# A change to a kernel

A Trainium2 kernel in raw Bass. Each change is traced through the code before it is run; then its result is given, and at the end why.

## The kernel

This version passes the check below. Parts that the changes do not touch are left out, as marked.

~~~python
from contextlib import ExitStack
import numpy as np
import concourse.bass as bass
from concourse import mybir
P = 128
B, S, S2, D = 8, 256, 512, 128
NTILE = B * S // P
QT = S // P
KT = S2 // P
CHUNK = 512
NCHUNK = B * S // CHUNK
HEADS = 16
BIG = 2.0 ** 100
# ... lines 14 to 16 left out
I32 = mybir.dt.int32
U8 = mybir.dt.uint8
# ... lines 19 to 22 left out
class Phase:
# ... lines 24 to 31 left out
    def sb(self, name, shape, dt=F32):
        return self.stack.enter_context(self.nc.sbuf_tensor(f"{self.name}_{name}", shape, dt))
    def ps(self, name, shape, dt=F32):
        return self.stack.enter_context(self.nc.psum_tensor(f"{self.name}_{name}", shape, dt))
    def sem(self, name):
        handle = self.nc.alloc_semaphore(f"{self.name}_{name}")
        Phase.used.append(handle)
        return handle
# ... lines 40 to 44 left out
    def block(self):
        return self.nc.Block(no_gpsimd_drain=True)
class Resident:
    pass
# ... lines 49 to 55 left out
            def _(sp):
                sp.dma_start(raw_gates[:, 0:4], io["g_xattn"].partition_broadcast(P)).then_inc(gates_in, 16)
                sp.dma_start(raw_gates[:, 4:8], io["g_ffn"].partition_broadcast(P)).then_inc(gates_in, 16)
                sp.dma_start(res.ident[:], io["c_ident"]).then_inc(loaded, 16)
                sp.dma_start(res.X[:], io["x"].rearrange("(t p) d -> p t d", p=P)).then_inc(loaded, 16)
                sp.wait_ge(loaded, 32)
            @block.scalar
            def _(act):
                act.wait_ge(gates_in, 32)
                act.activation(res.gates[:], raw_gates[:], ACT.Tanh).then_inc(gates_done, 1)
                act.wait_ge(gates_done, 1)
            @block.vector
            def _(dve):
                dve.memset(res.ones[:], 1.0).then_inc(ones_done, 1)
                dve.memset(res.onesb[:], 1.0).then_inc(ones_done, 1)
                dve.wait_ge(loaded, 32)
                dve.tensor_copy(res.identb[:], res.ident[:]).then_inc(cast_done, 1)
                dve.wait_ge(cast_done, 1)
                dve.wait_ge(ones_done, 2)
def norm_phase(nc, io, res, name, transposed=True):
    with Phase(nc, name) as ph:
# ... lines 77 to 86 left out
        xn_done, turned, copied = ph.sem("xn_done"), ph.sem("turned"), ph.sem("copied")
# ... lines 88 to 113 left out
            def _(act):
                act.wait_ge(var_done, 1)
                act.activation(std[:], var_eps[:], ACT.Sqrt).then_inc(std_done, 1)
                if transposed:
                    for c in range(NCHUNK):
                        act.wait_ge(turned, c + 1)
                        act.copy(res.xnT[:, c * CHUNK:(c + 1) * CHUNK], psT[c % 2][:]).then_inc(copied, 1)
                    act.wait_ge(copied, NCHUNK)
            @block.tensor
            def _(pe):
                if transposed:
                    for c in range(NCHUNK):
                        if c >= 2:
                            pe.wait_ge(copied, c - 1)
                        for k in range(4):
                            t = 4 * c + k
                            pe.wait_ge(xn_done, t + 1)
                            last = pe.transpose(psT[c % 2][:, k * P:(k + 1) * P], res.xn[:, t, :], res.ident[:])
                        last.then_inc(turned, 1)
def store_phase(nc, io, res):
    with Phase(nc, "store") as ph:
        stored = ph.sem("stored")
        with ph.block() as block:
            @block.sync
            def _(sp):
                sp.dma_start(io["out"].rearrange("(t p) d -> p t d", p=P), res.X[:]).then_inc(stored, 16)
                sp.wait_ge(stored, 16)
# ... lines 141 to 143 left out
def layer0_attention(nc, io, res):
    scale = 1.0 / float(np.sqrt(L0_E))
    with Phase(nc, "a0") as ph:
        Q = ph.sb("Q", [P, NTILE, D])
# ... lines 148 to 160 stand in the diff
        bkv = ph.sb("bkv", [P, 2, 2 * D])
        psQ = [ph.ps(f"psQ{i}", [P, CHUNK]) for i in range(2)]
        psKV = [ph.ps(f"psKV{i}", [P, 2, 2 * D]) for i in range(2)]
        w_in, ctx_in = ph.sem("w_in"), [ph.sem(f"ctx_in{i}") for i in range(4)]
        q_ready, kv_ready, q_out, kv_out = ph.sem("q_ready"), ph.sem("kv_ready"), ph.sem("q_out"), ph.sem("kv_out")
        n_w = 7
        with ph.block() as block:
            @block.sync
            def _(sp):
                sp.dma_start(wq[:], io["L0_WqT"]).then_inc(w_in, 16)
                sp.dma_start(wkv[:, 0:D], io["L0_WkT"]).then_inc(w_in, 16)
                sp.dma_start(wkv[:, D:2 * D], io["L0_WvT"]).then_inc(w_in, 16)
                sp.dma_start(bq[:], io["L0_bq"].partition_broadcast(P)).then_inc(w_in, 16)
                for j, name in enumerate(("L0_bk", "L0_bv")):
                    for two in range(2):
                        if j == 1 and two == 1:
                            continue
                        sp.dma_start(bkv[:, two, j * D:(j + 1) * D], io[name].partition_broadcast(P)).then_inc(w_in, 16)
                sp.dma_start(bkv[:, 1, D:2 * D], io["L0_bv"].partition_broadcast(P)).then_inc(ctx_in[0], 16)
# ... lines 180 to 182 left out
            def _(pe):
                pe.wait_ge(w_in, 16 * n_w)
                for t in range(NTILE):
                    if t % 4 == 0:
                        pe.wait_ge(ctx_in[t // 4], 32 if t == 0 else 16)
# ... lines 188 to 190 left out
                    pe.matmul(psQ[t % 2][:, 0:D], res.xnT[:, t * P:(t + 1) * P], wq[:], start=True, stop=True).then_inc(q_ready, 1)
                    for two in range(2):
                        last = pe.matmul(psKV[t % 2][:, two, :], ctxT[:, t, :, two], wkv[:], start=True, stop=True)
                    last.then_inc(kv_ready, 1)
            @block.vector
            def _(dve):
                dve.wait_ge(w_in, 16 * n_w)
                dve.wait_ge(ctx_in[0], 32)
                for t in range(NTILE):
                    dve.wait_ge(q_ready, t + 1)
                    dve.tensor_tensor(Q[:, t, :], psQ[t % 2][:, 0:D], bq[:], ALU.add).then_inc(q_out, 1)
# ... lines 202 to 208 stand in the diff
        m0 = [ph.sb(f"m0_{i}", full) for i in range(2)]
        sc = [ph.sb(f"sc_{i}", full) for i in range(2)]
        ex = [ph.sb(f"ex_{i}", full) for i in range(2)]
# ... lines 212 to 215 left out
        den = ph.sb("den", [P, rows])
        rec = ph.sb("rec", [P, rows])
        osum = ph.sb("osum", [P, 2, rows])
# ... lines 219 to 224 stand in the diff
        def kv_of(M, t, e):
            v = M[:, bass.ds(t, 1), :, :].rearrange("p o c (s h e) -> p e o h (c s)", h=L0_HEADS, e=L0_E)
            return v[:, e, :, :, :].to_broadcast(full)
        def flat(a):
            return a[:].rearrange("p l h s -> p (l h) s")
        with ph.block() as block:
            @block.gpsimd
            def _(pool):
                def products(t, b):
                    pool.tensor_tensor(m0[b][:], q_of(t, 0), kv_of(K, t, 0), ALU.mult).then_inc(m0_done, 1)
                def subtract(t, b):
                    pool.wait_ge(max_done, t + 1)
                    pool.tensor_tensor(flat(sc[b]), flat(sc[b]), mx[b][:].unsqueeze(2).to_broadcast([P, rows, L0_KEYS]),
                                       ALU.subtract).then_inc(sub_done, 1)
                def weighted(t, b):
                    pool.wait_ge(exp_done, t + 1)
                    pool.tensor_tensor(pv0[b][:], ex[b][:], kv_of(V, t, 0), ALU.mult).then_inc(pv0_done, 1)
# ... lines 242 to 249 left out
                subtract(0, 0)
                with pool.Fori(0, (NTILE - 2) // 2) as i:
                    for k in range(2):
# ... lines 253 to 264 stand in the diff
                    dve.tensor_tensor(m1[:], q_of(t, 1), kv_of(K, t, 1), ALU.mult).then_inc(m1_done, 1)
                    dve.wait_ge(m0_done, t + 1)
                    dve.wait_ge(m1_done, t + 1)
                    if not first:
                        dve.wait_ge(exp_done, t - 1)
                    dve.tensor_tensor(sc[b][:], m0[b][:], m1[:], ALU.add).then_inc(add_done, 1)
                    dve.wait_ge(add_done, t + 1)
                    dve.tensor_reduce(mx[b][:], flat(sc[b]), AX.X, ALU.max).then_inc(max_done, 1)
                def back(t, b):
                    dve.wait_ge(exp_done, t + 1)
                    dve.tensor_reduce(den[:], flat(ex[b]), AX.X, ALU.add).then_inc(den_done, 1)
                    dve.tensor_tensor(pv1[:], ex[b][:], kv_of(V, t, 1), ALU.mult).then_inc(pv1_done, 1)
# ... lines 277 to 296 left out
def project_out(nc, io, res, ph, O, wo_name, bo_name, gate):
    wo = ph.sb("wo", [P, D])
    bo = ph.sb("bo", [1, D])
    OT = [ph.sb(f"OT{i}", [P, CHUNK]) for i in range(2)]
    psT = [ph.ps(f"psT{i}", [P, CHUNK]) for i in range(2)]
    psY = [ph.ps(f"psY{i}", [P, CHUNK]) for i in range(2)]
    w_in, turned, copied, projected, added = (ph.sem(n) for n in ("w_in", "turned", "copied", "projected", "added"))
    with ph.block() as block:
        @block.sync
        def _(sp):
            sp.dma_start(wo[:], io[wo_name]).then_inc(w_in, 16)
            sp.dma_start(bo[:], io[bo_name].unsqueeze(0)).then_inc(w_in, 16)
# ... lines 309 to 330 left out
        def _(act):
            for c in range(NCHUNK):
                act.wait_ge(turned, c + 1)
                if c >= 2:
                    act.wait_ge(projected, c - 1)
                act.copy(OT[c % 2][:], psT[c % 2][:]).then_inc(copied, 1)
        @block.vector
        def _(dve):
            for c in range(NCHUNK):
                dve.wait_ge(projected, c + 1)
                x = res.X[:, 4 * c:4 * c + 4, :].rearrange("p t d -> p (t d)")
                dve.scalar_tensor_tensor(x, psY[c % 2][:], gate, x, ALU.mult, ALU.add).then_inc(added, 1)
            dve.wait_ge(added, NCHUNK)
def experts(nc, io, res, name, E, H, act_fn, weights, biases, out_bias, combine, gate_done=None):
# ... lines 345 to 347 left out
    with Phase(nc, name) as ph:
# ... lines 349 to 355 left out
        psY = [ph.ps(f"psY{i}", [P, 4, D]) for i in range(2)]
        w_in = [ph.sem(f"w_in{i}") for i in range(2)]
# ... lines 358 to 360 left out
        with ph.block() as block:
            @block.sync
            def _(sp):
                def load(e, b):
                    ds = bass.ds(e, 1)
# ... lines 366 to 456 left out
def route(nc, io, res, name, E, top_k, w_name, b_name, finish):
    EP = max(E, 8)
    with Phase(nc, name) as ph:
# ... lines 460 to 471 left out
        w_in, logits, biased, topped, shifted, exped, summed, inverted, normed = (
            ph.sem(n) for n in ("w_in", "logits", "biased", "topped", "shifted", "exped", "summed", "inverted", "normed"))
# ... lines 474 to 477 left out
            def _(sp):
                sp.dma_start(wg[:], io[w_name]).then_inc(w_in, 16)
                sp.dma_start(iota[:], io["c_iota"][0:E].partition_broadcast(P)).then_inc(w_in, 16)
                if b_name:
                    sp.dma_start(bg[:], io[b_name].partition_broadcast(P)).then_inc(w_in, 16)
            @block.tensor
            def _(pe):
                pe.wait_ge(w_in, 48 if b_name else 32)
                for t in range(NTILE):
                    last = pe.matmul(psL[:, t, :], res.xnT[:, t * P:(t + 1) * P], wg[:], start=True, stop=True)
                last.then_inc(logits, 1)
            @block.scalar
            def _(act):
                act.wait_ge(shifted, 1)
                act.activation(prob[:], prob[:], ACT.Exp).then_inc(exped, 1)
# ... lines 493 to 524 left out
def layer0_experts(nc, io, res):
    E, H, capacity = 8, 512, 256
    wide = [P, NTILE, E]
    with Phase(nc, "f0") as outer:
        combine = outer.sb("combine", [P, E, NTILE])
        def keep_by_capacity(ph, prob, val, onehot):
            tri = ph.sb("tri", [P, P])
# ... lines 532 to 535 left out
            first = ph.sb("first", [P, E])
# ... lines 537 to 542 left out
                def _(sp):
                    sp.dma_start(tri[:], io["c_tri"]).then_inc(tri_in, 16)
                @block.tensor
                def _(pe):
                    pe.wait_ge(tri_in, 16)
                    for k in range(2):
                        pe.matmul(psC[k][:], tri[:], onehot[:, k], start=True, stop=False, skip_group_check=True)
                        for t in range(NTILE - 1):
                            last = pe.matmul(psC[k][:, t + 1:, :], res.ones[:], onehot[:, k, t:t + 1, :].to_broadcast([P, NTILE - 1 - t, E]),
                                             start=False, stop=(t == NTILE - 2), skip_group_check=True)
                        last.then_inc(counted, 1)
                    for t in range(NTILE):
                        last = pe.matmul(psT[:], res.ones[:], onehot[:, 0, t, :], start=(t == 0), stop=(t == NTILE - 1))
                    last.then_inc(counted, 1)
# ... lines 557 to 584 left out
def layer2_experts(nc, io, res):
    E, top_k = 15, 3
    with Phase(nc, "f2") as outer:
        combine = outer.sb("combine", [P, E + 1, NTILE])
        def chosen(ph, prob, val, onehot):
            mask = ph.sb("mask", [P, NTILE, E])
            step = ph.sem("step")
            with ph.block() as block:
                @block.vector
                def _(dve):
                    dve.tensor_copy(combine[:, 0, :], res.gates[:, 6:7].to_broadcast([P, NTILE])).then_inc(step, 1)
                    dve.tensor_tensor(mask[:], onehot[:, 0], onehot[:, 1], ALU.add).then_inc(step, 1)
                    dve.wait_ge(step, 2)
                    dve.tensor_tensor(mask[:], mask[:], onehot[:, 2], ALU.add).then_inc(step, 1)
                    dve.wait_ge(step, 3)
                    dve.scalar_tensor_tensor(combine[:, 1:, :].rearrange("p e t -> p t e"), mask[:], res.gates[:, 6:7], prob[:],
                                             ALU.mult, ALU.mult).then_inc(step, 1)
                    dve.wait_ge(step, 4)
        route(nc, io, res, "f2r", E, top_k, "L2_router_W", "L2_router_b", chosen)
        experts(nc, io, res, "f2e", E + 1, D, ACT.Relu, (io["L2_W1"], io["L2_W2"]), io["L2_b1"], io["L2_b2"], combine)
HEAD_E = D // HEADS
PAIRS = HEADS // 2
PAIR_ROWS = 2 * HEAD_E
COMBOS = ((0, 0), (0, 1), (0, 2), (1, 0), (1, 1), (2, 0))
COMBO_ROWS = len(COMBOS) * PAIR_ROWS
RING = 3
V_COLS = 32
SLOT = HEAD_E + 1
QUAD = 4
# ... lines 614 to 697 stand in the diff
                    dve.tensor_tensor(rest[:], y[n % 2][:], p0, ALU.subtract).then_inc(split, 1)
                    dve.wait_ge(split, 4 * n + 2)
# ... lines 700 to 705 stand in the diff
                    dve.wait_ge(pos_split, 1)
                    dve.tensor_copy(p0, posf[:]).then_inc(pos_split, 1)
                    dve.wait_ge(pos_split, 2)
                    dve.tensor_tensor(posr[:], posf[:], p0, ALU.subtract).then_inc(pos_split, 1)
                    dve.wait_ge(pos_split, 3)
# ... lines 711 to 749 stand in the diff
        max_rest = ph.sb("max_rest", [HALF * QT, P])
        max_parts = [ph.sb(f"max_parts{i}", [HALF * QT, 3, P], BF16) for i in range(2)]
        probs = [ph.sb(f"probs{i}", [P, KT, S]) for i in range(2 * QUAD)]
        OT = ph.sb("OT", [P, 2, S])
        den, rec = ph.sb("den", [P, 4, 4, 2]), ph.sb("rec", [P, 4, 4, 2])
        A = ph.sb("A", [P, QT, D])
        AT = ph.sb("AT", [P, S])
        junk = [ph.sb(f"junk{i}", [P, S2], BF16) for i in range(2)]
        carrier = [ph.sb(f"carrier{i}", [P, 1]) for i in range(2)]
        if cfg.slopes:
# ... lines 760 to 816 stand in the diff
        max_scored, max_read = ph.sem("max_scored"), ph.sem("max_read")
        max_turned, max_split = ph.sem("max_turned"), ph.sem("max_split")
        max_in = [ph.sem(f"max_in{i}") for i in range(2)]
# ... lines 820 to 822 left out
        back_turned, back_copied, projected, added = (ph.sem(n) for n in ("back_turned", "back_copied", "projected", "added"))
# ... lines 824 to 833 left out
        with ph.block() as block:
# ... lines 835 to 1035 left out
            def _(dve):
# ... lines 1037 to 1058 left out
                def split_max(v, half):
                    done = (2 * v + half) * n_split
                    dve.wait_ge(max_turned, 2 * v + half + 1)
                    m, parts = psX[0:HALF * QT, 0:P], max_parts[half]
# ... lines 1063 to 1090 left out
                normalise(B - 1)
                add(B - 1)
                dve.wait_ge(added, B)
WIDE_E = 64
# ... lines 1095 to 1154 stand in the diff
        q_b = [ph.sb(f"q_b{i}", [P, S], BF16) for i in range(4)]
        values = [ph.sb(f"values{i}", [P, KT, WIDE_V]) for i in range(RING)]
        max_row = [ph.sb(f"max_row{i}", [P, HEADS * S], BF16) for i in range(RING)]
        mx = [ph.sb(f"mx{i}", [P, HEADS * QT]) for i in range(RING)]
        max_b = ph.sb("max_b", [HEADS * QT, P], BF16)
        probs = [ph.sb(f"probs{i}", [P, KT, S]) for i in range(4)]
        half_sum = [ph.sb(f"half_sum{i}", [P, 2, S]) for i in range(2)]
        key_sum = [ph.sb(f"key_sum{i}", [P, S]) for i in range(4)]
        rec = ph.sb("rec", [P, S])
        OT = ph.sb("OT", [P, W_PAIRS, S])
# ... lines 1165 to 1168 left out
        psY = ph.ps("psY", [P, CHUNK])
# ... lines 1170 to 1179 left out
        projected, added = ph.sem("projected"), ph.sem("added")
# ... lines 1181 to 1190 left out
        with ph.block() as block:
# ... lines 1192 to 1212 left out
            def _(pool):
                for r in range(RING):
                    pool.memset(max_row[r][:], 0.0).then_inc(zeroed, 1)
                def heads(w, first):
# ... lines 1217 to 1396 left out
def layer1_int8(nc, io, res):
    with Phase(nc, "q1") as ph:
# ... lines 1399 to 1401 left out
        wq = ph.sb("wq", [P, D], BF16)
# ... lines 1403 to 1410 left out
        psY = [ph.ps(f"psY{i}", [P, 4, D]) for i in range(2)]
        w_in, step, w_turned, w_copied = (ph.sem(n) for n in ("w_in", "step", "w_turned", "w_copied"))
        rounded, turned, copied, made, scaled, added = (ph.sem(n) for n in ("rounded", "turned", "copied", "made", "scaled", "added"))
        with ph.block() as block:
            @block.sync
            def _(sp):
                sp.dma_start(wT[:], io["L1_rhsT"]).then_inc(w_in, 16)
# ... lines 1418 to 1480 left out
            def _(act):
                for c in range(NCHUNK):
                    act.wait_ge(turned, c + 1)
                    act.copy(xq[:, c * CHUNK:(c + 1) * CHUNK], psT[c % 2][:]).then_inc(copied, 1)
def layer3_ternary(nc, io, res):
    with Phase(nc, "q3") as ph:
# ... lines 1487 to 1491 left out
        wq = ph.sb("wq", [P, D], BF16)
        bias = ph.sb("bias", [P, D])
# ... lines 1494 to 1499 left out
        psY = [ph.ps(f"psY{i}", [P, 4, D]) for i in range(2)]
        w_in, step, x_reduced, x_turned, x_topped, w_reduced, w_summed = (
            ph.sem(n) for n in ("w_in", "step", "x_reduced", "x_turned", "x_topped", "w_reduced", "w_summed"))
        rounded, ternary, turned, copied, made, scaled, added = (
# ... lines 1504 to 1506 left out
            def _(sp):
                sp.dma_start(w[:], io["L3_wT"]).then_inc(w_in, 16)
                sp.dma_start(bias[:], io["L3_bias"].partition_broadcast(P)).then_inc(w_in, 16)
# ... lines 1510 to 1568 left out
            def _(act):
                for c in range(NCHUNK):
                    act.wait_ge(turned, c + 1)
                    act.copy(xq[:, c * CHUNK:(c + 1) * CHUNK], psT[c % 2][:]).then_inc(copied, 1)
def more_layouts(a, io):
# ... lines 1574 to 1594 left out
    for part in range(3):
# ... lines 1596 to 1603 left out
    io["L1_bv"] = a["L1_xattn_b_value"].reshape(W_PAIRS, P).T
    io["L1_bp"] = a["L1_xattn_b_projection"]
def build(nc, io, stop=99, start=0):
    res = Resident()
    with Phase(nc, "res") as ph:
        res.X = ph.sb("X", [P, NTILE, D])
        res.xn = ph.sb("xn", [P, NTILE, D])
        res.xnT = ph.sb("xnT", [P, NTILE * P])
        res.gates = ph.sb("gates", [P, 8])
        res.ident = ph.sb("ident", [P, P])
# ... lines 1614 to 1619 stand in the diff
            lambda: (norm_phase(nc, io, res, "n1"), layer0_experts(nc, io, res)),
            lambda: (norm_phase(nc, io, res, "n2"), layer1_attention(nc, io, res)),
            lambda: (norm_phase(nc, io, res, "n3", transposed=False), layer1_int8(nc, io, res)),
# ... lines 1623 to 1635 left out
    io = {
        "x": a["x"].reshape(B * S, D),
        "ctxT": np.ascontiguousarray(a["ctx_1024"].reshape(B * S2, D).T),
        "g_xattn": a["g_xattn"], "g_ffn": a["g_ffn"],
        "c_ident": np.eye(P, dtype=np.float32),
    }
# ... lines 1642 to 1656 left out
    io = {n: nc.dram_tensor(f"in_{n}", v.shape, mybir.dt.from_np(v.dtype), kind="ExternalInput").ap() for n, v in arrays.items()}
# ... lines 1658 to 1661 left out
~~~

## The check

Each version is built for the chip and then run in the instruction-level simulator with its race detector on. The run must end, and the outputs must be finite and agree with the reference within bounds. A version can fail by a data race, a semaphore race, a deadlock, NaN or inf, wrong values, a read of memory that it has not written, or a refusal by the build. The simulator fills memory that was never written with NaN and refuses most reads of bytes that still belong to an earlier tile.

## Change 1, to the kernel above

~~~diff
--- before.py
+++ after.py
@@ -148,13 +148,13 @@
         K = ph.sb("K", [P, NTILE, 2, D])
         V = ph.sb("V", [P, NTILE, 2, D])
         O = ph.sb("O", [P, NTILE, D])
-        project_qkv_layer0(nc, io, res, Q, K, V)
-        attend_layer0(nc, Q, K, V, O, scale)
+        ctxT = ph.sb("ctxT", [P, NTILE, P, 2])
+        project_qkv_layer0(nc, io, res, Q, K, V, ctxT)
+        attend_layer0(nc, io, res, Q, K, V, O, ctxT, scale)
         with Phase(nc, "a0o") as po:
             project_out(nc, io, res, po, O, "L0_WoT", "L0_bo", res.gates[:, 0:1])
-def project_qkv_layer0(nc, io, res, Q, K, V):
+def project_qkv_layer0(nc, io, res, Q, K, V, ctxT):
     with Phase(nc, "a0p") as ph:
-        ctxT = ph.sb("ctxT", [P, NTILE, P, 2])
         wq = ph.sb("wq", [P, D])
         wkv = ph.sb("wkv", [P, 2 * D])
         bq = ph.sb("bq", [P, D])
@@ -202,7 +202,9 @@
                     dve.wait_ge(kv_ready, t + 1)
                     dve.tensor_tensor(K[:, t], psKV[t % 2][:, :, 0:D], bkv[:, :, 0:D], ALU.add).then_inc(kv_out, 1)
                     dve.tensor_tensor(V[:, t], psKV[t % 2][:, :, D:2 * D], bkv[:, :, D:2 * D], ALU.add).then_inc(kv_out, 1)
-def attend_layer0(nc, Q, K, V, O, scale):
+def attend_layer0(nc, io, res, Q, K, V, O, ctxT, scale):
+    n_chunks = B * S2 // CHUNK
+    fold_scale = 1.0 / float(np.sqrt(WIDE_E))
     full = [P, L0_GROUPS, L0_HEADS, L0_KEYS]
     rows = L0_GROUPS * L0_HEADS
     with Phase(nc, "a0a") as ph:
@@ -219,6 +221,21 @@
         m0_done, m1_done, add_done, max_done = (ph.sem(n) for n in ("m0_done", "m1_done", "add_done", "max_done"))
         sub_done, exp_done, pv0_done, pv1_done = (ph.sem(n) for n in ("sub_done", "exp_done", "pv0_done", "pv1_done"))
         den_done, rec_done, osum_done, norm_done = (ph.sem(n) for n in ("den_done", "rec_done", "osum_done", "norm_done"))
+        w1q, w1k = ph.sb("w1q", [WIDE_E, HEADS, D]), ph.sb("w1k", [WIDE_E, HEADS, D])
+        b1q, b1v, b1p = ph.sb("b1q", [WIDE_E, HEADS]), ph.sb("b1v", [P, W_PAIRS]), ph.sb("b1p", [1, D])
+        wk = [ph.sb(f"wk{i}", [P, D]) for i in range(2)]
+        bk = ph.sb("bk", [1, D])
+        minus_i = ph.sb("minus_i", [P, P], BF16)
+        parts = [ph.sb(f"parts{i}", [P, 3, CHUNK], BF16) for i in range(2)]
+        psG = [ph.ps(f"psG{i}", [P, 4, D]) for i in range(2)]
+        psB = ph.ps("psB", [P, HEADS])
+        psR = ph.ps("psR", [1, D])
+        psK = [ph.ps(f"psK{i}", [P, CHUNK]) for i in range(2)]
+        w_in, folded, fold_copied = ph.sem("w_in"), ph.sem("folded"), ph.sem("fold_copied")
+        minus_done = ph.sem("minus_done")
+        k_made, k_cut = [ph.sem(f"k_made{i}") for i in range(2)], [ph.sem(f"k_cut{i}") for i in range(2)]
+        k_stored = [ph.sem(f"k_stored{i}") for i in range(2)]
+        n_w = 10
         def q_of(t, e):
             v = Q[:, bass.ds(t, 1), :].rearrange("p o (l h e) -> p (o l) h e", h=L0_HEADS, e=L0_E)
             return v[:, :, :, e:e + 1].to_broadcast(full)
@@ -253,12 +270,86 @@
                         step(2 * i + 1 + k, (1 + k) % 2)
                 step(NTILE - 1, 1, last=True)
                 weighted(NTILE - 1, 1)
+            @block.sync
+            def _(sp):
+                sp.dma_start(w1q[:], io["L1_wq"].rearrange("n e d -> e n d")).then_inc(w_in, 16)
+                sp.dma_start(w1k[:], io["L1_wk"].rearrange("n e d -> e n d")).then_inc(w_in, 16)
+                sp.dma_start(b1q[:], io["L1_bq"]).then_inc(w_in, 16)
+                sp.dma_start(b1v[:], io["L1_bv"]).then_inc(w_in, 16)
+                sp.dma_start(b1p[:], io["L1_bp"]).then_inc(w_in, 16)
+                sp.dma_start(res.wv1[:], io["L1_wv"]).then_inc(w_in, 16)
+                sp.dma_start(res.wo1[:], io["L1_wo"].rearrange("(c p) d -> p c d", p=P)).then_inc(w_in, 16)
+                sp.dma_start(wk[0][:], io["L2_WkT"]).then_inc(w_in, 16)
+                sp.dma_start(wk[1][:], io["L3_WkT"]).then_inc(w_in, 16)
+                sp.dma_start(bk[:], io["L3_bk"].unsqueeze(0)).then_inc(w_in, 16)
+                sp.wait_ge(w_in, 16 * n_w)
+                with sp.Fori(0, n_chunks) as n:
+                    for l in range(2):
+                        sp.wait_ge(k_cut[l], 3 * n + 3)
+                        sp.dma_start(res.keys[l][bass.ds(n, 1)].rearrange("o c f k -> f (o c) k"), parts[l][:]).then_inc(k_stored[l], 16)
+                for l in range(2):
+                    sp.wait_ge(k_stored[l], 16 * n_chunks)
+            @block.tensor
+            def _(pe):
+                def chunk(n, first):
+                    keys = ctxT[:, bass.ds(2 * n, 2)].rearrange("d t n c -> d (t n c)")
+                    for l in range(2):
+                        if not first:
+                            pe.wait_ge(k_cut[l], 3 * n)
+                        last = pe.matmul(psK[l][:], wk[l][:], keys, start=True, stop=False, skip_group_check=True)
+                        if l == 1:
+                            last = pe.matmul(psK[l][:], bk[:], res.ones[0:1, :].unsqueeze(1).to_broadcast([1, CHUNK // P, P]),
+                                             start=False, stop=False, skip_group_check=True)
+                        last.then_inc(k_made[l], 1)
+                    for part in range(2):
+                        for l in range(2):
+                            pe.wait_ge(k_cut[l], 3 * n + part + 1)
+                            pe.matmul(psK[l][:], minus_i[:], parts[l][:, part, :], start=False, stop=(part == 1), skip_group_check=True).then_inc(k_made[l], 1)
+                pe.wait_ge(w_in, 16 * n_w)
+                for n in range(HEADS):
+                    if n % 4 == 0 and n >= 8:
+                        pe.wait_ge(fold_copied, n // 4 - 1)
+                    last = pe.matmul(psG[n // 4 % 2][:, n % 4, :], w1q[:, n, :], w1k[:, n, :], start=True, stop=True)
+                    if n % 4 == 3:
+                        last.then_inc(folded, 1)
+                for n in range(HEADS):
+                    pe.matmul(psB[:, n:n + 1], w1k[:, n, :], b1q[:, n:n + 1], start=True, stop=True)
+                for p in range(W_PAIRS):
+                    pe.matmul(psR[:], b1v[:, p:p + 1], res.wo1[:, p, :], start=(p == 0), stop=False)
+                pe.matmul(psR[:], res.ones[0:1, 0:1], b1p[:], start=False, stop=True).then_inc(folded, 1)
+                pe.wait_ge(minus_done, 1)
+                chunk(0, True)
+                with pe.Fori(1, n_chunks) as n:
+                    chunk(n, False)
             @block.scalar
             def _(act):
-                with act.Fori(0, NTILE // 2) as i:
-                    for b in range(2):
-                        act.wait_ge(sub_done, 2 * i + b + 1)
-                        act.activation(ex[b][:], sc[b][:], ACT.Exp, scale=scale).then_inc(exp_done, 1)
+                def exponential(t, b):
+                    act.wait_ge(sub_done, t + 1)
+                    act.activation(ex[b][:], sc[b][:], ACT.Exp, scale=scale).then_inc(exp_done, 1)
+                def cut(n, part, first):
+                    for l in range(2):
+                        if part == 0 and not first:
+                            act.wait_ge(k_stored[l], 16 * n)
+                        act.wait_ge(k_made[l], 3 * n + part + 1)
+                        act.copy(parts[l][:, part, :], psK[l][:]).then_inc(k_cut[l], 1)
+                act.activation(minus_i[:], res.ident[:], ACT.Identity, scale=-1.0).then_inc(minus_done, 1)
+                exponential(0, 0)
+                for c in range(HEADS // 4):
+                    act.wait_ge(folded, c + 1)
+                    act.activation(res.G[:, 4 * c:4 * c + 4, :], psG[c % 2][:], ACT.Identity, scale=fold_scale).then_inc(fold_copied, 1)
+                act.wait_ge(folded, HEADS // 4 + 1)
+                act.activation(res.q_bias[:], psB[:], ACT.Identity, scale=fold_scale).then_inc(fold_copied, 1)
+                act.copy(res.bias_row1[:], psR[:]).then_inc(fold_copied, 1)
+                exponential(1, 1)
+                for part in range(3):
+                    cut(0, part, True)
+                with act.Fori(1, n_chunks) as i:
+                    exponential(2 * i, 0)
+                    cut(i, 0, False)
+                    cut(i, 1, False)
+                    exponential(2 * i + 1, 1)
+                    cut(i, 2, False)
+                act.wait_ge(fold_copied, HEADS // 4 + 2)
             @block.vector
             def _(dve):
                 def front(t, b, first=False):
@@ -614,84 +705,110 @@
 QUADS = HEADS // QUAD
 HALF = HEADS // 2
 class LayerTwo:
-    name, weights, q_bias = "a2", "L2", False
+    name, weights, keys, q_bias = "a2", "L2", 0, False
     scale = 1.0 / float(np.sqrt(HEAD_E))
     gate, sink, slopes = 2, 1.0, True
 class LayerThree:
-    name, weights, q_bias = "a3", "L3", True
+    name, weights, keys, q_bias = "a3", "L3", 1, True
     scale = float(D) ** -0.5
     gate, sink, slopes = 3, 0.0, False
-def split_and_store(nc, io, res, cfg, qs, ks, ps_scr, bias_row, wo):
-    n_q, n_k = NCHUNK, B * S2 // CHUNK
+def prepare(nc, io, res, cfg, qs, pos_scr, k_op, q_op, values, consts):
+    wo, wv, bias_row = consts.wo, consts.wv, consts.bias_row
     with Phase(nc, cfg.name + "p") as ph:
-        wq, wk = ph.sb("wq", [P, D]), ph.sb("wk", [P, D])
-        bq, bk, bv = ph.sb("bq", [P, 1]), ph.sb("bk", [P, 1]), ph.sb("bv", [P, 1])
-        bqs = ph.sb("bqs", [P, 1])
-        bo = ph.sb("bo", [1, D])
-        ctx = [ph.sb(f"ctx{i}", [P, CHUNK]) for i in range(2)]
+        wq = ph.sb("wq", [P, D])
+        bq, bv, bqs, bo = ph.sb("bq", [P, 1]), ph.sb("bv", [P, 1]), ph.sb("bqs", [P, 1]), ph.sb("bo", [1, D])
         y = [ph.sb(f"y{i}", [P, CHUNK]) for i in range(2)]
         rest = ph.sb("rest", [P, CHUNK])
         parts = [ph.sb(f"parts{i}", [P, 3, CHUNK], BF16) for i in range(2)]
-        pos = ph.sb("pos", [B, S2], I32)
-        posf, posr = ph.sb("posf", [B, S2]), ph.sb("posr", [B, S2])
-        pos_parts = ph.sb("pos_parts", [B, 3, S2], BF16)
+        if cfg.slopes:
+            pos = ph.sb("pos", [B, S2], I32)
+            posf, posr = ph.sb("posf", [B, S2]), ph.sb("posr", [B, S2])
+            pos_parts = ph.sb("pos_parts", [B, 3, S2], BF16)
+            slopes, slopes_b = ph.sb("slopes", [9, HEADS, S]), ph.sb("slopes_b", [9, HEADS, S], BF16)
+        else:
+            tri_i, triT_i, padT_i = ph.sb("tri_i", [P, QT, S2], U8), ph.sb("triT_i", [P, KT, S], U8), ph.sb("padT_i", [P, B, KT], U8)
+            pad_i = ph.sb("pad_i", [P, B, S2], U8)
         psY = [ph.ps(f"psY{i}", [P, CHUNK]) for i in range(2)]
         psB = ph.ps("psB", [1, D])
-        w_in, ctx_in, projected, biased = ph.sem("w_in"), [ph.sem(f"ctx_in{i}") for i in range(2)], ph.sem("projected"), ph.sem("biased")
+        w_in, const_in, projected, biased = ph.sem("w_in"), ph.sem("const_in"), ph.sem("projected"), ph.sem("biased")
         split, pos_split, bias_made, bias_scaled = ph.sem("split"), ph.sem("pos_split"), ph.sem("bias_made"), ph.sem("bias_scaled")
-        stored, row_done = [ph.sem(f"stored{i}") for i in range(2)], ph.sem("row_done")
-        n_w = 3 + 4 * cfg.q_bias + cfg.slopes
+        stored, pos_stored, row_done = [ph.sem(f"stored{i}") for i in range(2)], ph.sem("pos_stored"), ph.sem("row_done")
+        cleared, ones_set, slopes_cut, slopes_in, masks_made, pads_made = (
+            ph.sem(n) for n in ("cleared", "ones_set", "slopes_cut", "slopes_in", "masks_made", "pads_made"))
+        n_w = 3 + 3 * cfg.q_bias
+        n_const = 2 if cfg.slopes else 4
         w = cfg.weights
         with ph.block() as block:
             @block.sync
             def _(sp):
                 sp.dma_start(wq[:], io[w + "_WqT"]).then_inc(w_in, 16)
-                sp.dma_start(wk[:], io[w + "_WkT"]).then_inc(w_in, 16)
                 sp.dma_start(wo[:], io[w + "_WoT"]).then_inc(w_in, 16)
+                sp.dma_start(wv[:], io[w + "_WvT"]).then_inc(w_in, 16)
                 if cfg.q_bias:
-                    for t, b in ((bq, "_bq"), (bk, "_bk"), (bv, "_bv")):
+                    for t, b in ((bq, "_bq"), (bv, "_bv")):
                         sp.dma_start(t[:], io[w + b].unsqueeze(1)).then_inc(w_in, 16)
                     sp.dma_start(bo[:], io[w + "_bo"].unsqueeze(0)).then_inc(w_in, 16)
                 if cfg.slopes:
-                    sp.dma_start(pos[:], io["key_pos"]).then_inc(w_in, 16)
-                for n in range(n_k):
-                    if n >= 2:
-                        sp.wait_ge(projected, n_q + n - 1)
-                    sp.dma_start(ctx[n % 2][:], io["ctxT"][:, n * CHUNK:(n + 1) * CHUNK]).then_inc(ctx_in[n % 2], 16)
+                    sp.dma_start(pos[:], io["key_pos"]).then_inc(const_in, 16)
+                    sp.dma_start(slopes[:], io["c_slopes"]).then_inc(const_in, 16)
+                else:
+                    sp.dma_start(tri_i[:], io["tri"].rearrange("(t p) k -> p t k", p=P)).then_inc(const_in, 16)
+                    sp.dma_start(triT_i[:], io["triT"].rearrange("(t p) q -> p t q", p=P)).then_inc(const_in, 16)
+                    sp.dma_start(padT_i[:], io["padT"]).then_inc(const_in, 16)
+                    sp.dma_start(pad_i[:].rearrange("p b k -> p (b k)"), io["pad"].partition_broadcast(P)).then_inc(const_in, 16)
+                for n in range(NCHUNK):
+                    sp.wait_ge(split, 4 * n + 4)
+                    for b in range(2):
+                        sp.dma_start(qs[2 * n + b].rearrange("c f q -> f c q"), parts[n % 2][:, :, b * S:(b + 1) * S]).then_inc(stored[n % 2], 16)
+                if cfg.slopes:
+                    sp.wait_ge(pos_split, 5)
+                    sp.dma_start(pos_scr, pos_parts[:]).then_inc(pos_stored, 16)
+                    sp.wait_ge(slopes_cut, 1)
+                    sp.wait_ge(cleared, 3 * RING)
+                    for r in range(RING):
+                        sp.dma_start(q_op[r][COMBO_ROWS:COMBO_ROWS + 9], slopes_b[:]).then_inc(slopes_in, 16)
+                    sp.wait_ge(pos_stored, 16)
+                    sp.wait_ge(slopes_in, 16 * RING)
+                for i in range(2):
+                    sp.wait_ge(stored[i], 16 * NCHUNK)
             @block.tensor
             def _(pe):
                 pe.wait_ge(w_in, 16 * n_w)
-                for n in range(n_q + n_k):
+                for n in range(NCHUNK):
                     if n >= 2:
                         pe.wait_ge(biased, n - 1)
-                    if n < n_q:
-                        pe.matmul(psY[n % 2][:], wq[:], res.xnT[:, n * CHUNK:(n + 1) * CHUNK], start=True, stop=True).then_inc(projected, 1)
-                    else:
-                        m = n - n_q
-                        pe.wait_ge(ctx_in[m % 2], 16 * (m // 2 + 1))
-                        pe.matmul(psY[n % 2][:], wk[:], ctx[m % 2][:], start=True, stop=True).then_inc(projected, 1)
+                    pe.matmul(psY[n % 2][:], wq[:], res.xnT[:, n * CHUNK:(n + 1) * CHUNK], start=True, stop=True).then_inc(projected, 1)
                 if cfg.q_bias:
                     pe.matmul(psB[:], bv[:], wo[:], start=True, stop=True).then_inc(bias_made, 1)
             @block.scalar
             def _(act):
                 if cfg.q_bias:
                     act.wait_ge(bias_scaled, 1)
-                for n in range(n_q + n_k):
+                for n in range(NCHUNK):
                     act.wait_ge(projected, n + 1)
                     if n >= 2:
                         act.wait_ge(split, 4 * (n - 1))
-                    is_q = n < n_q
-                    bias = (bqs if is_q else bk)[:] if cfg.q_bias else 0.0
-                    act.activation(y[n % 2][:], psY[n % 2][:], ACT.Identity, bias=bias, scale=cfg.scale if is_q else 1.0).then_inc(biased, 1)
+                    act.activation(y[n % 2][:], psY[n % 2][:], ACT.Identity, bias=bqs[:] if cfg.q_bias else 0.0, scale=cfg.scale).then_inc(biased, 1)
+                act.wait_ge(const_in, 16 * n_const)
+                if cfg.slopes:
+                    act.copy(slopes_b[:], slopes[:]).then_inc(slopes_cut, 1)
+                else:
+                    act.copy(consts.pad[:], pad_i[:]).then_inc(pads_made, 1)
+                    act.copy(consts.padT[:], padT_i[:]).then_inc(pads_made, 1)
+                    act.wait_ge(pads_made, 2)
             @block.vector
             def _(dve):
                 dve.wait_ge(w_in, 16 * n_w)
                 if cfg.q_bias:
                     dve.tensor_scalar(bqs[:], bq[:], cfg.scale, None, ALU.mult).then_inc(bias_scaled, 1)
-                for n in range(n_q + n_k):
+                for r in range(RING):
+                    dve.memset(q_op[r][:], 0.0).then_inc(cleared, 1)
+                    dve.memset(k_op[r][:], 1.0).then_inc(cleared, 1)
+                    dve.memset(values[r][:], 0.0).then_inc(cleared, 1)
+                for n in range(NCHUNK):
                     dve.wait_ge(biased, n + 1)
                     if n >= 2:
-                        dve.wait_ge(stored[n % 2], 32 * (n // 2) if n - 2 < n_q else 32 * (n_q // 2) + 16 * ((n - n_q) // 2))
+                        dve.wait_ge(stored[n % 2], 32 * (n // 2))
                     p0, p1, p2 = (parts[n % 2][:, k, :] for k in range(3))
                     dve.tensor_copy(p0, y[n % 2][:]).then_inc(split, 1)
                     dve.wait_ge(split, 4 * n + 1)
@@ -700,6 +817,7 @@
                     dve.tensor_copy(p1, rest[:]).then_inc(split, 1)
                     dve.wait_ge(split, 4 * n + 3)
                     dve.tensor_tensor(p2, rest[:], p1, ALU.subtract).then_inc(split, 1)
+                dve.wait_ge(const_in, 16 * n_const)
                 if cfg.slopes:
                     p0, p1, p2 = (pos_parts[:, k, :] for k in range(3))
                     dve.tensor_copy(posf[:], pos[:]).then_inc(pos_split, 1)
@@ -711,39 +829,38 @@
                     dve.tensor_copy(p1, posr[:]).then_inc(pos_split, 1)
                     dve.wait_ge(pos_split, 4)
                     dve.tensor_tensor(p2, posr[:], p1, ALU.subtract).then_inc(pos_split, 1)
+                else:
+                    dve.tensor_scalar(consts.tri[:], tri_i[:], BIG, None, ALU.mult).then_inc(masks_made, 1)
+                    dve.tensor_scalar(consts.triT[:], triT_i[:], BIG, None, ALU.mult).then_inc(masks_made, 1)
+                dve.wait_ge(cleared, 3 * RING)
+                for r in range(RING):
+                    for s in range(2):
+                        heads = values[r][:].rearrange("p k (g s j) m -> p (k g) s j m", g=2, s=2)[:, :, s, :, s * SLOT + HEAD_E]
+                        dve.memset(heads, 1.0).then_inc(ones_set, 1)
                 if cfg.q_bias:
                     dve.wait_ge(bias_made, 1)
                     dve.tensor_tensor(bias_row[:], psB[:], bo[:], ALU.add).then_inc(row_done, 1)
                     dve.wait_ge(row_done, 1)
-            @block.gpsimd
-            def _(pool):
-                for n in range(n_q + n_k):
-                    pool.wait_ge(split, 4 * n + 4)
-                    if n < n_q:
-                        for b in range(2):
-                            pool.dma_start(qs[2 * n + b].rearrange("c f q -> f c q"), parts[n % 2][:, :, b * S:(b + 1) * S]).then_inc(stored[n % 2], 16)
-                    else:
-                        pool.dma_start(ks[n - n_q].rearrange("c f k -> f c k"), parts[n % 2][:]).then_inc(stored[n % 2], 16)
-                n_stored = 32 * (n_q // 2) + 16 * (n_k // 2)
-                if cfg.slopes:
-                    pool.wait_ge(pos_split, 5)
-                    pool.dma_start(ps_scr, pos_parts[:]).then_inc(stored[0], 16)
-                pool.wait_ge(stored[0], n_stored + 16 * cfg.slopes)
-                pool.wait_ge(stored[1], n_stored)
+                dve.wait_ge(ones_set, 2 * RING)
+                if not cfg.slopes:
+                    dve.wait_ge(masks_made, 2)
 def narrow_attention(nc, io, res, cfg):
     rows = COMBO_ROWS + (9 if cfg.slopes else 0)
     with Phase(nc, cfg.name) as ph:
         qs = nc.dram_tensor(cfg.name + "_qs", [B, 3, D, S], BF16).ap()
-        ks = nc.dram_tensor(cfg.name + "_ks", [B, 3, D, S2], BF16).ap()
+        ks = res.keys[cfg.keys]
         pos_scr = nc.dram_tensor(cfg.name + "_pos", [B, 3, S2], BF16).ap()
-        wo = ph.sb("wo", [P, D])
-        wv = ph.sb("wv", [P, D])
-        bias_row = ph.sb("bias_row", [1, D])
-        split_and_store(nc, io, res, cfg, qs, ks, pos_scr, bias_row, wo)
+        consts = Resident()
+        wo, wv, bias_row = consts.wo, consts.wv, consts.bias_row = ph.sb("wo", [P, D]), ph.sb("wv", [P, D]), ph.sb("bias_row", [1, D])
+        if not cfg.slopes:
+            tri, triT = consts.tri, consts.triT = ph.sb("tri", [P, QT, S2], BF16), ph.sb("triT", [P, KT, S], BF16)
+            padT = consts.padT = ph.sb("padT", [P, B, KT])
+            pad = consts.pad = ph.sb("pad", [P, B, S2], BF16)
         k_op = [ph.sb(f"k_op{i}", [P, PAIRS, S2], BF16) for i in range(RING)]
         q_op = [ph.sb(f"q_op{i}", [P, HEADS, S], BF16) for i in range(RING)]
         cT = [ph.sb(f"cT{i}", [P, S2]) for i in range(RING)]
         values = [ph.sb(f"values{i}", [P, KT, HEADS, V_COLS]) for i in range(RING)]
+        prepare(nc, io, res, cfg, qs, pos_scr, k_op, q_op, values, consts)
         madd = [ph.sb(f"madd{i}", [P, QT, S2], BF16) for i in range(RING)]
         maddT = [ph.sb(f"maddT{i}", [P, KT, S], BF16) for i in range(RING)]
         mx = [ph.sb(f"mx{i}", [P, HEADS * QT]) for i in range(RING)]
@@ -760,57 +877,11 @@
             mask_i = [ph.sb(f"mask{i}", [P, QT, S2], I32) for i in range(RING)]
             maskT_i = [ph.sb(f"maskT{i}", [P, KT, S], I32) for i in range(RING)]
         else:
-            tri, triT = ph.sb("tri", [P, QT, S2], BF16), ph.sb("triT", [P, KT, S], BF16)
-            padT = ph.sb("padT", [P, B, KT])
             padT_now = [ph.sb(f"padT_now{i}", [P, KT]) for i in range(RING)]
-            pad = ph.sb("pad", [P, B, S2], BF16)
         psM = [ph.ps(f"psM{i}", [P, S2]) for i in range(2)]
         psE = [ph.ps(f"psE{i}", [P, KT, S]) for i in range(2)]
         psO = ph.ps("psO", [P, 2, S])
         psX = ph.ps("psX", [P, CHUNK])
-        with Phase(nc, cfg.name + "c") as pc:
-            const_in, const_done, static_done = pc.sem("const_in"), pc.sem("const_done"), pc.sem("static_done")
-            if cfg.slopes:
-                slopes = pc.sb("slopes", [P, HEADS, S])
-            else:
-                tri_i, triT_i, padT_i = pc.sb("tri_i", [P, QT, S2], U8), pc.sb("triT_i", [P, KT, S], U8), pc.sb("padT_i", [P, B, KT], U8)
-                pad_i = pc.sb("pad_i", [P, B, S2], U8)
-            with pc.block() as block:
-                @block.sync
-                def _(sp):
-                    sp.dma_start(wv[:], io[cfg.weights + "_WvT"]).then_inc(const_in, 16)
-                    if cfg.slopes:
-                        sp.dma_start(slopes[COMBO_ROWS:COMBO_ROWS + 9], io["c_slopes"]).then_inc(const_in, 16)
-                    else:
-                        sp.dma_start(tri_i[:], io["tri"].rearrange("(t p) k -> p t k", p=P)).then_inc(const_in, 16)
-                        sp.dma_start(triT_i[:], io["triT"].rearrange("(t p) q -> p t q", p=P)).then_inc(const_in, 16)
-                        sp.dma_start(padT_i[:], io["padT"]).then_inc(const_in, 16)
-                        sp.dma_start(pad_i[:].rearrange("p b k -> p (b k)"), io["pad"].partition_broadcast(P)).then_inc(const_in, 16)
-                    sp.wait_ge(const_in, 32 if cfg.slopes else 80)
-                @block.gpsimd
-                def _(pool):
-                    for r in range(RING):
-                        pool.memset(k_op[r][:], 1.0).then_inc(static_done, 1)
-                        pool.memset(values[r][:], 0.0).then_inc(static_done, 1)
-                @block.vector
-                def _(dve):
-                    for r in range(RING):
-                        dve.memset(q_op[r][:], 0.0).then_inc(const_done, 1)
-                    dve.wait_ge(const_in, 32 if cfg.slopes else 80)
-                    dve.wait_ge(const_done, RING)
-                    dve.wait_ge(static_done, 2 * RING)
-                    for r in range(RING):
-                        if cfg.slopes:
-                            dve.tensor_copy(q_op[r][COMBO_ROWS:COMBO_ROWS + 9], slopes[COMBO_ROWS:COMBO_ROWS + 9]).then_inc(const_done, 1)
-                        for s in range(2):
-                            heads = values[r][:].rearrange("p k (g s j) m -> p (k g) s j m", g=2, s=2)[:, :, s, :, s * SLOT + HEAD_E]
-                            dve.memset(heads, 1.0).then_inc(const_done, 1)
-                    if not cfg.slopes:
-                        dve.tensor_scalar(tri[:], tri_i[:], BIG, None, ALU.mult).then_inc(const_done, 1)
-                        dve.tensor_scalar(triT[:], triT_i[:], BIG, None, ALU.mult).then_inc(const_done, 1)
-                        dve.tensor_copy(padT[:], padT_i[:]).then_inc(const_done, 1)
-                        dve.tensor_copy(pad[:], pad_i[:]).then_inc(const_done, 1)
-                    dve.wait_ge(const_done, 4 * RING if cfg.slopes else 3 * RING + 4)
         n_loads = 2 * len(COMBOS) + len(COMBOS) + 1 + (3 + 2 if cfg.slopes else 0)
         loaded = [ph.sem(f"loaded{i}") for i in range(RING)]
         masked = ph.sem("masked")
@@ -1095,60 +1166,11 @@
 WIDE_V = HEADS * WIDE_E
 W_PAIRS = HEADS // 2
 VC = WIDE_V // CHUNK
-def fold_weights(nc, io, res, G, q_bias, wv, wo, bias_row):
-    scale = 1.0 / 8.0
-    with Phase(nc, "a1p") as ph:
-        wq, wk = ph.sb("wq", [WIDE_E, HEADS, D]), ph.sb("wk", [WIDE_E, HEADS, D])
-        bq = ph.sb("bq", [WIDE_E, HEADS])
-        bv = ph.sb("bv", [P, W_PAIRS])
-        bp = ph.sb("bp", [1, D])
-        psG = [ph.ps(f"psG{i}", [P, 4, D]) for i in range(2)]
-        psB = ph.ps("psB", [P, HEADS])
-        psR = ph.ps("psR", [1, D])
-        w_in, folded, copied, bias_made, bias_done = (ph.sem(n) for n in ("w_in", "folded", "copied", "bias_made", "bias_done"))
-        with ph.block() as block:
-            @block.sync
-            def _(sp):
-                sp.dma_start(wq[:], io["L1_wq"].rearrange("n e d -> e n d")).then_inc(w_in, 16)
-                sp.dma_start(wk[:], io["L1_wk"].rearrange("n e d -> e n d")).then_inc(w_in, 16)
-                sp.dma_start(bq[:], io["L1_bq"]).then_inc(w_in, 16)
-                sp.dma_start(bv[:], io["L1_bv"]).then_inc(w_in, 16)
-                sp.dma_start(bp[:], io["L1_bp"]).then_inc(w_in, 16)
-                sp.dma_start(wv[:], io["L1_wv"]).then_inc(w_in, 16)
-                sp.dma_start(wo[:], io["L1_wo"].rearrange("(c p) d -> p c d", p=P)).then_inc(w_in, 16)
-            @block.tensor
-            def _(pe):
-                pe.wait_ge(w_in, 16 * 7)
-                for n in range(HEADS):
-                    if n % 4 == 0 and n >= 8:
-                        pe.wait_ge(copied, n // 4 - 1)
-                    last = pe.matmul(psG[n // 4 % 2][:, n % 4, :], wq[:, n, :], wk[:, n, :], start=True, stop=True)
-                    if n % 4 == 3:
-                        last.then_inc(folded, 1)
-                for n in range(HEADS):
-                    pe.matmul(psB[:, n:n + 1], wk[:, n, :], bq[:, n:n + 1], start=True, stop=True)
-                for p in range(W_PAIRS):
-                    last = pe.matmul(psR[:], bv[:, p:p + 1], wo[:, p, :], start=(p == 0), stop=(p == W_PAIRS - 1))
-                last.then_inc(bias_made, 1)
-            @block.vector
-            def _(dve):
-                for c in range(HEADS // 4):
-                    dve.wait_ge(folded, c + 1)
-                    dve.tensor_scalar(G[:, 4 * c:4 * c + 4, :], psG[c % 2][:], scale, None, ALU.mult).then_inc(copied, 1)
-                dve.wait_ge(bias_made, 1)
-                dve.tensor_scalar(q_bias[:], psB[:], scale, None, ALU.mult).then_inc(bias_done, 1)
-                dve.tensor_tensor(bias_row[:], psR[:], bp[:], ALU.add).then_inc(bias_done, 1)
-                dve.wait_ge(bias_done, 2)
 def layer1_attention(nc, io, res):
     halves = 2
     with Phase(nc, "a1") as ph:
         max_scr = nc.dram_tensor("a1_max", [RING, HEADS * QT, P], BF16).ap()
-        G = ph.sb("G", [P, HEADS, D])
-        q_bias = ph.sb("q_bias", [P, HEADS])
-        wv = ph.sb("wv", [P, WIDE_V])
-        wo = ph.sb("wo", [P, W_PAIRS, D])
-        bias_row = ph.sb("bias_row", [1, D])
-        fold_weights(nc, io, res, G, q_bias, wv, wo, bias_row)
+        G, q_bias, wv, wo, bias_row = res.G, res.q_bias, res.wv1, res.wo1, res.bias_row1
         cT = [ph.sb(f"cT{i}", [P, S2]) for i in range(RING)]
         cTb = [ph.sb(f"cTb{i}", [P, S2], BF16) for i in range(RING)]
         q_op = [ph.sb(f"q_op{i}", [P, HEADS, S]) for i in range(RING)]
@@ -1614,6 +1636,12 @@
         res.identb = ph.sb("identb", [P, P], BF16)
         res.ones = ph.sb("ones", [P, P])
         res.onesb = ph.sb("onesb", [P, P], BF16)
+        res.G = ph.sb("G", [P, HEADS, D])
+        res.q_bias = ph.sb("q_bias", [P, HEADS])
+        res.wv1 = ph.sb("wv1", [P, WIDE_V])
+        res.wo1 = ph.sb("wo1", [P, W_PAIRS, D])
+        res.bias_row1 = ph.sb("bias_row1", [1, D])
+        res.keys = [nc.dram_tensor(f"keys{i}", [B, 3, D, S2], BF16).ap() for i in (2, 3)]
         load_phase(nc, io, res)
         steps = [
             lambda: (norm_phase(nc, io, res, "n0"), layer0_attention(nc, io, res)),
~~~

### Trace

1. The hunks, in the diff's order.
 - a0: `ctxT` [P,16,P,2] moves from phase a0p to a0. `attend_layer0` also receives io, res and ctxT.
 - a0a: new tiles w1q, w1k, b1q, b1v, b1p, wk, bk, minus_i and parts. New PSUM: psG×2, psB, psR, psK×2. New semaphores, with `n_w = 10`.
 - a0a block: new sync and tensor programs; the scalar program interleaves exponentials, folds and cuts.
 - Layers 2/3: `split_and_store` becomes `prepare`, without the key projection. It takes in the constant set-up, clears on DVE and stores from sync.
 - `narrow_attention`: keys come from `res.keys`, the "c" phase is removed, and allocation order changes.
 - Layer 1: `fold_weights` is removed and its results come from res.
 - `build`: res gains G, q_bias, wv1, wo1, bias_row1 and two DRAM key tensors.

2. `ctxT` lifetime and layout. Is it written before the new PE reads? The projection's PE waits `ctx_in[t // 4]` for all four groups inside the a0p block, and a0a is a later block. DRAM `ctxT` has 4096 columns = 16·128·2, and `ctxT[:, bass.ds(2 * n, 2)]` flattened gives 512 columns, exactly batch n of S2 = 512. `n_chunks` = 8 = B, so `res.keys[l][bass.ds(n, 1)]` covers indices 0 to 7.

3. PSUM in a0a. psG: 4·128·4 = 2048 B, one bank each. psK: 2048 B each. psB and psR take one bank each. That is six of eight, if attention itself uses none; its printed work is on Pool, DVE and ACT, and the omitted lines show no tensor program.

4. Weight loads. The ten `dma_start` lines each add 16, so `16 * n_w` = 160 is met only by all ten. PE's first matmul waits for 160; sync waits for it too, which completes `res.wv1` and `res.wo1` inside the block.

5. Folding. n=0..3 write psG[0] (folded 1), n=4..7 psG[1] (folded 2). n=8 waits fold_copied 1 and n=12 waits 2, so neither bank is rewritten before ACT has read it. psB and psR follow; the closing `ones[0:1, 0:1]` by `b1p` matmul adds the bias and raises folded to 5. Could psB still be unfinished when ACT sees 5? The Trainium skill's tensor-engine page says MATMULs complete in program order, so psB is done. fold_copied ends at 4+2 = 6, the final wait. 1/sqrt(64) equals the old 1/8.

6. Cut protocol, n=0. PE writes psK[0] and psK[1], k_made = 1 each. ACT `cut(0,0)` copies to part 0, k_cut = 1. PE waits 1 and adds `minus_i`·p0, leaving y−p0, k_made = 2. ACT writes part 1, k_cut = 2. PE subtracts part 1, k_made = 3. ACT writes part 2, k_cut = 3. Sync waits 3 and stores; k_stored = 16.
 n=4: PE waits k_cut 12, ACT waits k_stored 64 before part 0, sync waits k_cut 15.
 n=7: PE waits 21, k_made reaches 24, sync waits 24, k_stored ends at 128 = 16·8.
 At most one store per l is in flight, because `cut(n,0)` waits for 16n; no increment from a later DMA can stand in for an earlier one.

7. Mid-group reads. Does ACT's read of psK between accumulating matmuls collide or lose the sum? Each PE write to psK[l] waits for k_cut of the previous read, and each read waits for k_made. The PSUM page allows a synchronised read of a partial sum in mid-group. psK[0] and psK[1] are separate banks, so one `start=True` does not clear the other's bits. The bias matmul has `start=False` on columns already marked written, so it adds `bk` by feature row, as the old [P,1] bias did. Its moving operand is [1,4,128] against a flat 512-column output; sizes agree, and nothing printed shows a rank check.

8. Deadlock on ACT. Exponentials now queue behind cuts. Exponentials depend on Pool and DVE; cuts on PE and sync. PE and sync never wait for exp_done, and Pool and DVE never wait for k_cut in printed lines. `cut(i,0)` needs the store of i−1, released by `cut(i-1,2)` earlier on ACT. Indices run 0, 1, then 2i and 2i+1 for i=1..7, reaching 15, with b matching parity. ex reuse still rests on `sub_done`, t+1, as before. No cycle.

9. `prepare` counts. w_in: wq, wo, wv plus bq, bv, bo: 3 or 6 = n_w. const_in: 2 or 4 DMAs = n_const. cleared 9 and ones_set 6 match. For n=2 DVE waits stored[0] ≥ 32, both stores of n=0; each side ends at 4·16 = 64, the sync wait. Stores moved to sync are bf16 to bf16, so HWDGE needs no cast.

10. Slopes rows. Could the DMA into `q_op[r][96:105]` race the memset, or read slopes_b early? Sync waits `slopes_cut` 1 and `cleared` 9 first, then slopes_in 48. The ones memset into `values` waits cleared 9. pad and padT have pads_made 2, masks masks_made 2, pos_parts pos_split 5; pos_stored is waited for. The removed block's waits therefore each have a successor.

11. Space, layer 2 main phase. Res 26144 + 16960 = 43104. wo, wv, bias_row 1536. k_op, q_op, values 24576 each plus cT 6144 = 79872. madd, maddT, mx 12672. max_rest through carrier 41224. Masks 24576. Sum 202984 B against about 208 KiB: about 10 KB spare. Layer 3 is smaller. PSUM there: 2 + 4 + 1 + 1 = 8 banks, with prepare's banks already released.

12. Space in a0a. Res 43104 + a0 65536 + new tiles 24928 = 133568 B, leaving about 79,200 B for the attention tiles, whose size rests on `L0_HEADS` and `L0_KEYS` in lines not printed. The total cannot be formed; experts of layers 0 and 2 also gain 16960 B without a printed sum.

13. Key identity. wk[0] is L2 into keys[0], wk[1] is L3 with bk into keys[1]; `cfg.keys` is 0 and 1 accordingly. Sync's final k_stored waits put both in DRAM before layer 2 reads them.

14. Weighing. No race, cycle or miscount was found. The riskiest new access is ACT's read of psK in mid-group, closed by `act.wait_ge(k_made[l], 3 * n + part + 1)` and PE's matching k_cut wait. The residual risk is unprinted space in a0a or the experts, or an operand-shape check at build. The forecast is a pass.

Verdict before the run: it passes the check (chance of passing: 79 in 100).

### Result

The version passed the check.

## Why change 1 passed

A near version failed with a semaphore race:

~~~text
SemaphoreRace: DVE (I-13075) increments semaphore 157:a3p_masks_made from 2 to 3 and is not ordered after Activation (I-13091)'s wait for it >= 2, which can be met by Activation (I-13024) (incremented it to 1), Activation (I-13025) (incremented it to 2) and also by Activation (I-13024) (incremented it to 1) and this update: on hardware the wait may pass after either.
~~~

From that version to this one:

~~~diff
--- before.py
+++ after.py
@@ -734,6 +734,6 @@
         split, pos_split, bias_made, bias_scaled = ph.sem("split"), ph.sem("pos_split"), ph.sem("bias_made"), ph.sem("bias_scaled")
         stored, pos_stored, row_done = [ph.sem(f"stored{i}") for i in range(2)], ph.sem("pos_stored"), ph.sem("row_done")
-        cleared, ones_set, slopes_cut, slopes_in, masks_made = (
-            ph.sem(n) for n in ("cleared", "ones_set", "slopes_cut", "slopes_in", "masks_made"))
+        cleared, ones_set, slopes_cut, slopes_in, masks_made, pads_made = (
+            ph.sem(n) for n in ("cleared", "ones_set", "slopes_cut", "slopes_in", "masks_made", "pads_made"))
         n_w = 3 + 3 * cfg.q_bias
         n_const = 2 if cfg.slopes else 4
@@ -794,7 +794,7 @@
                     act.copy(slopes_b[:], slopes[:]).then_inc(slopes_cut, 1)
                 else:
-                    act.copy(consts.pad[:], pad_i[:]).then_inc(masks_made, 1)
-                    act.copy(consts.padT[:], padT_i[:]).then_inc(masks_made, 1)
-                    act.wait_ge(masks_made, 2)
+                    act.copy(consts.pad[:], pad_i[:]).then_inc(pads_made, 1)
+                    act.copy(consts.padT[:], padT_i[:]).then_inc(pads_made, 1)
+                    act.wait_ge(pads_made, 2)
             @block.vector
             def _(dve):
@@ -844,5 +844,5 @@
                 dve.wait_ge(ones_set, 2 * RING)
                 if not cfg.slopes:
-                    dve.wait_ge(masks_made, 4)
+                    dve.wait_ge(masks_made, 2)
 def narrow_attention(nc, io, res, cfg):
     rows = COMBO_ROWS + (9 if cfg.slopes else 0)
~~~

Layer 3's `prepare` builds its constants on two engines with nothing ordering them. Activation copies `consts.pad` and `consts.padT`, while DVE multiplies `consts.tri` and `consts.triT`; each starts after `const_in`. The near version failed at that pair.

What keeps it right is a counter per engine. Both copies raise `pads_made`, so `act.wait_ge(pads_made, 2)` can only be met by Activation's own two increments. Only DVE raises `masks_made`, so `dve.wait_ge(masks_made, 2)` can only be met by its two multiplies.

In the near version all four raised `masks_made`. Activation waited for 2 and DVE for 4. The message lists the two ways to reach 2: I-13024 with I-13025, or I-13024 with DVE's update. In the second case Activation's wait passes while one of its copies is still unfinished. The total of 4 was sound; the partial threshold on a shared counter was not.

The deciding rule behind the message: the increments that can meet a wait must be fixed, and a later increment that could stand in for a counted one must be ordered after that wait or after the increments that the wait counted. The DMA skill page warns of a similar mix-up when two DMAs in flight share one semaphore. Whether the early wait would spoil data on a chip was not run.

The trace in hindsight. The forecast was right. Step 10 decided it, with "pad and padT have pads_made 2, masks masks_made 2": it gives the two separate counts, but in one clause, without asking which engine raises each, and step 14 put the main risk elsewhere, in the reads of `psK`.

The recounts agree, among them 202984 B, 24928 B, `k_stored` 128 and `stored` 64.

Step 3 leaned on left-out lines for PSUM use by attention, step 12 on unprinted shapes for space, and step 7 on no rank check being printed. The pass settles the builder's acceptance of that matmul operand and of the space in layer 0's attention and the experts.

To carry over. When constant set-up is split between two unordered engines, check for each wait below a semaphore's final total that only one set of increments can reach it; a correct total does not cover a partial wait.
